# Filler matmuls on the tensor engine during the prologue, and an early Silu activation before the last output copy

A Trainium2 kernel in raw Bass, reviewed for correctness before it was run.

## The reference

~~~python
import numpy as np
import jax
import jax.numpy as jnp
def _softmax(x, axis=-1):
    return jax.nn.softmax(x, axis=axis)
def _gelu(x):
    return jax.nn.gelu(x, approximate=True)
def _silu(x):
    return jax.nn.silu(x)
def _sigmoid(x):
    return jax.nn.sigmoid(x)
def _layernorm(x, axis=-1, eps=1e-05):
    m = jnp.mean(x, axis=axis, keepdims=True)
    v = jnp.var(x, axis=axis, keepdims=True)
    return (x - m) / jnp.sqrt(v + eps)
def _scatter_add(tgt, idx, src, axis=0):
    return tgt.at[idx].add(src)
def _segment_sum(src, seg, n):
    return jax.ops.segment_sum(src, seg, n)
kernel_name = 'mk_seq_postln_d1_jaxref_r8_3904c6'
def setup_inputs(seed: int=0):
    np.random.seed(seed)
    _w = jnp.asarray
    def _L0_attn_setup():
        import jax, jax.numpy as jnp
        import numpy as np
        D_MODEL, N_HEADS, BATCH, SEQ = (128, 16, 2, 256)
        def get_freqs(seq, n_dim):
            inv_freq = 1.0 / 10000.0 ** (jnp.arange(0, n_dim, 2, dtype=jnp.float32) / n_dim)
            pos = jnp.arange(seq, dtype=jnp.float32)
            return pos[:, None] * inv_freq[None, :]
        def rope(x, freq):
            cos = jnp.cos(freq)[None, :, None, :]
            sin = jnp.sin(freq)[None, :, None, :]
            x1, x2 = (x[..., ::2], x[..., 1::2])
            r1 = x1 * cos - x2 * sin
            r2 = x1 * sin + x2 * cos
            return jnp.stack([r1, r2], axis=-1).reshape(x.shape)
        key = jax.random.key(seed)
        ks = jax.random.split(key, 5)
        w_scale = 0.01
        return {'x': jax.random.normal(ks[0], (BATCH, SEQ, D_MODEL), dtype=jnp.float32), 'qw': jax.random.normal(ks[1], (D_MODEL, D_MODEL), dtype=jnp.float32) * w_scale, 'kw': jax.random.normal(ks[2], (D_MODEL, D_MODEL), dtype=jnp.float32) * w_scale, 'vw': jax.random.normal(ks[3], (D_MODEL, D_MODEL), dtype=jnp.float32) * w_scale, 'ow': jax.random.normal(ks[4], (D_MODEL, D_MODEL), dtype=jnp.float32) * w_scale}
    _L0_attn_in = _L0_attn_setup()
    def _L0_ffn_setup():
        import jax, jax.numpy as jnp
        import numpy as np
        B, S, D, F, E, K = (4, 256, 128, 512, 4, 2)
        key = jax.random.key(seed)
        k = jax.random.split(key, 6)
        x = jax.random.normal(k[0], (B, S, D), jnp.float32)
        router_w = jax.random.normal(k[1], (D, E), jnp.float32) * D ** (-0.5)
        router_b = jnp.zeros((E,), jnp.float32)
        w1 = jax.random.normal(k[2], (E, D, F), jnp.float32) * 0.02
        w3 = jax.random.normal(k[3], (E, D, F), jnp.float32) * 0.02
        w2 = jax.random.normal(k[4], (E, F, D), jnp.float32) * 0.02
        return {'x': x, 'router_w': router_w, 'router_b': router_b, 'w1': w1, 'w3': w3, 'w2': w2}
    _L0_ffn_in = _L0_ffn_setup()
    _d = {'L0_attn_x': _L0_attn_in['x'], 'L0_attn_qw': _L0_attn_in['qw'], 'L0_attn_kw': _L0_attn_in['kw'], 'L0_attn_vw': _L0_attn_in['vw'], 'L0_attn_ow': _L0_attn_in['ow'], 'L0_ffn_router_w': _L0_ffn_in['router_w'], 'L0_ffn_router_b': _L0_ffn_in['router_b'], 'L0_ffn_w1': _L0_ffn_in['w1'], 'L0_ffn_w3': _L0_ffn_in['w3'], 'L0_ffn_w2': _L0_ffn_in['w2']}
    _x0 = _d['L0_attn_x']
    _d['L0_attn_x'] = jax.random.normal(jax.random.fold_in(jax.random.key(seed), 1), (2, 1024, 128), dtype=_x0.dtype)
    del _x0
    return _d
def reference(L0_attn_x, L0_attn_qw, L0_attn_kw, L0_attn_vw, L0_attn_ow, L0_ffn_router_w, L0_ffn_router_b, L0_ffn_w1, L0_ffn_w3, L0_ffn_w2):
    def _L0_attn_ref(x, qw, kw, vw, ow):
        import jax, jax.numpy as jnp
        import numpy as np
        D_MODEL, N_HEADS, BATCH, SEQ = (128, 16, 2, 256)
        def get_freqs(seq, n_dim):
            inv_freq = 1.0 / 10000.0 ** (jnp.arange(0, n_dim, 2, dtype=jnp.float32) / n_dim)
            pos = jnp.arange(seq, dtype=jnp.float32)
            return pos[:, None] * inv_freq[None, :]
        def rope(x, freq):
            cos = jnp.cos(freq)[None, :, None, :]
            sin = jnp.sin(freq)[None, :, None, :]
            x1, x2 = (x[..., ::2], x[..., 1::2])
            r1 = x1 * cos - x2 * sin
            r2 = x1 * sin + x2 * cos
            return jnp.stack([r1, r2], axis=-1).reshape(x.shape)
        batch, seq, dim = x.shape
        n_heads = N_HEADS
        n_dim = dim // n_heads
        Q = (x @ qw).astype(jnp.float32).reshape(batch, seq, n_heads, n_dim)
        K = (x @ kw).astype(jnp.float32).reshape(batch, seq, n_heads, n_dim)
        V = (x @ vw).astype(jnp.float32).reshape(batch, seq, n_heads, n_dim)
        freq = get_freqs(seq, n_dim)
        Q = rope(Q, freq)
        K = rope(K, freq)
        Q = jnp.transpose(Q, (0, 2, 1, 3))
        K = jnp.transpose(K, (0, 2, 1, 3))
        V = jnp.transpose(V, (0, 2, 1, 3))
        scale = jnp.sqrt(jnp.float32(n_dim))
        score = jnp.einsum('bhqd,bhkd->bhqk', Q, K) / scale
        causal = jnp.tril(jnp.ones((1, 1, seq, seq), dtype=jnp.float32))
        score = score - 10000000000.0 * (1.0 - causal)
        score = score - jnp.max(score, axis=-1, keepdims=True)
        weights = jax.nn.softmax(score, axis=-1)
        attn = jnp.einsum('bhqk,bhkd->bhqd', weights, V)
        merged = jnp.transpose(attn, (0, 2, 1, 3)).reshape(batch, seq, dim)
        return (merged @ ow).astype(x.dtype)
    def _L0_ffn_ref(x, router_w, router_b, w1, w3, w2):
        import jax, jax.numpy as jnp
        import numpy as np
        B, S, D, F, E, K = (4, 256, 128, 512, 4, 2)
        b, s, d = x.shape
        T = b * s
        e = router_w.shape[1]
        xf = x.reshape(T, d)
        logits = xf @ router_w + router_b
        probs = jax.nn.softmax(logits, axis=-1)
        top_p, top_i = jax.lax.top_k(probs, K)
        top_p = top_p / jnp.sum(top_p, axis=-1, keepdims=True)
        gates = jnp.zeros((T, e), xf.dtype).at[jnp.arange(T)[:, None], top_i].add(top_p)
        h = jax.nn.silu(jnp.einsum('td,edf->etf', xf, w1)) * jnp.einsum('td,edf->etf', xf, w3)
        expert_out = jnp.einsum('etf,efd->etd', h, w2)
        out = jnp.einsum('te,etd->td', gates, expert_out)
        return out.reshape(b, s, d)
    x = L0_attn_x
    x = _layernorm(x + _L0_attn_ref(x, L0_attn_qw, L0_attn_kw, L0_attn_vw, L0_attn_ow), axis=-1)
    x = _layernorm(x + _L0_ffn_ref(x, L0_ffn_router_w, L0_ffn_router_b, L0_ffn_w1, L0_ffn_w3, L0_ffn_w2), axis=-1)
    return x
_drawn_inputs = setup_inputs
def setup_inputs(seed=0):
    import zlib
    import numpy as np
    out = dict(_drawn_inputs(seed))
    spreads = {'L0_ffn_router_b': (0.0, 0.8)}
    factors = {'L0_attn_qw': 8.0,
     'L0_attn_kw': 8.0,
     'L0_attn_vw': 8.0,
     'L0_attn_ow': 8.0,
     'L0_ffn_router_w': 8.0,
     'L0_ffn_w1': 6.408,
     'L0_ffn_w3': 6.392,
     'L0_ffn_w2': 6.372}
    for name, (base, spread) in spreads.items():
        noise = np.random.default_rng([zlib.crc32(name.encode()), seed]).standard_normal(out[name].shape)
        drawn = base * np.exp(spread * noise) if base else spread * noise
        out[name] = jnp.asarray(drawn.astype(out[name].dtype))
    for name, factor in factors.items():
        out[name] = (out[name] * factor).astype(out[name].dtype)
    return out
~~~

## The kernel before

This version passed the check below.

Parts that the change does not touch are left out, as marked.

~~~python
from contextlib import ExitStack
import numpy as np
import concourse.bass as bass
from concourse import mybir
F32 = mybir.dt.float32
F32R = mybir.dt.float32r
BF16 = mybir.dt.bfloat16
ALU = mybir.AluOpType
ACT = mybir.ActivationFunctionType
AX = mybir.AxisListType
P = 128
B, S, D = 2, 1024, 128
H = 16
DH = D // H
E, F = 4, 512
T = B * S
EPS = 1e-5
GH = 4
QD = P // GH
NG = H // GH
GROUPS = B * NG
CH = 512
NC = S // CH
CHUNKS = T // CH
TI = CH // P
NPR = 2
HR = P // NPR
QB = P // NPR
NB = CH // QB
KT = S // P
PARTS = 3
PRODUCTS = 6
Q_AT = ((2, 5, 1), (1, 6, 4), (0, 1, 1))
K_AT = ((0, 3, 1), (3, 6, 2), (4, 5, 1))
KROWS = PRODUCTS * DH
QROWS = KROWS + PARTS
MASKED = -1e30
LOWEST = -3e38
FT = F // P
UNITS = E * FT
def s_width(j, half):
    return min(CH, QB * (j + 1) - half * CH)
S_UNITS = [(j // NB, prs, j, half) for j in range(S // QB) for half in range(j // NB + 1)
           for prs in (((0, 1),) if NPR * s_width(j, half) <= CH else ((0,), (1,)))]
def t_off(c, kt):
    return P * max(0, kt - TI * c)
def t_heads(c, kt):
    return 2 if CH - t_off(c, kt) > CH // 2 else GH
T_TILES = [(c, kt) for c in range(NC) for kt in range(TI * (c + 1))]
T_UNITS = [(c, kt, h) for c, kt in T_TILES for h in range(GH // t_heads(c, kt))]
T_END = [sum(u[:2] in T_TILES[:t + 1] for u in T_UNITS) for t in range(len(T_TILES))]
NS = len(S_UNITS)
NT = len(T_UNITS)
SEG_S = [sum(u[0] == c for u in S_UNITS) for c in range(NC)]
SEG_T = [sum(u[0] == c for u in T_UNITS) for c in range(NC)]
NPV = len(T_TILES)
SB = 3
TB = 2
HB = 4
PB = 4
C_STEPS = 16
C_AT = [2 + 16 * r // 14 for r in range(C_STEPS)]
PROJ_FIRST = 4
PROJ_AT = (5, 9)
V_AT = 3
T_AT, PV_AT = (25, 27, 28, 30, 31, 33), (31, 33, 35, 37)
LATE_STEPS = 7
LATE_AT = [(0, at) for at in (2, 4, 6, 8, 14, 16, 18, 20, 22, 24, 29, 32, 36)] \
    + [(1, at) for at in (2, 4, 6, 8, 10, 12, 14, 16, 18, 21, 24, 27, 30, 33, 36)]
assert len(LATE_AT) == LATE_STEPS * 4
S_LATE, S_EARLY = 0, 2
MROWS_AT, MROWS0_AT = 2, 9
PV_LAG, PV_LAG_LAST = 2, 3
E_LAST = 3
WARM = (CH - QB, CH - QB, P)
RES_FROM = 2
def stage_plan(with_s, with_t):
    s_units = S_UNITS if with_s else []
    t_units = [(u, 0) for u in T_UNITS[T_END[0]:]] if with_t else []
    def s_work(units):
        return sum(60 + len(prs) * s_width(j, half) for _, prs, j, half in units)
    def t_work(units):
        return sum(60 + t_heads(c, kt) * (CH - t_off(c, kt)) for (c, kt, _), _ in units)
    plan = []
    done_s = 0
    if not with_t:
        for unit in s_units:
            if done_s in PROJ_AT:
                plan.append(("P", PROJ_FIRST + 2 + PROJ_AT.index(done_s)))
            if done_s == V_AT:
                plan.append(("V", CHUNKS - 1))
            if done_s in T_AT:
                plan.append(("T", *T_UNITS[T_AT.index(done_s)], 1))
            if done_s in PV_AT:
                plan.append(("PV", 0, PV_AT.index(done_s), 1))
            plan.append(("S", *unit))
            done_s += 1
            if done_s == SEG_S[0] + 3:
                plan.append(("MROWS", 0))
        return [(*step, 0) if step[0] == "MROWS" else step for step in plan + [("OCOPY", 0, 1), ("END",)]]
    lag = PV_LAG_LAST
    def pv(t):
        c, kt = T_TILES[t]
        return [("PV", c, kt, 0)] + ([("OCOPY", c, 0)] if kt == TI * (c + 1) - 1 else [])
    for x, ((c, kt, h), ahead) in enumerate(t_units):
        at = T_UNITS.index((c, kt, h)) + NT * ahead
        plan.append(("T", c, kt, h, ahead))
        if not with_s and at in C_AT:
            plan.append(("C", C_AT.index(at)))
        part = min(1, t_work(t_units[S_LATE:x + 1]) / max(1, t_work(t_units[S_LATE:len(t_units) - S_EARLY])))
        while done_s < len(s_units) and s_work(s_units[:done_s + 1]) <= part * s_work(s_units):
            plan.append(("S", *s_units[done_s]))
            done_s += 1
        if with_t and at - lag + 1 in T_END:
            plan += pv(T_END.index(at - lag + 1))
        if with_t and at == MROWS_AT:
            plan.append(("MROWS", NC - 1))
        if with_s and with_t and at == MROWS0_AT:
            plan.append(("MROWS", 0))
    assert done_s == len(s_units)
    if not with_s:
# ... lines 122 to 126 left out
    uses = iter(range(len(plan)))
    return [(*step, next(uses)) if step[0] == "MROWS" else step for step in plan]
STEADY_ORDER = "sstsmtssspsttssspssttssppssttsspmssttsspssttsspssttssspssttsspssttsspsttpp"
FIRST_ORDER = "ssssmsssssssststsstsstsssttsspssttsspmsttssspssttsspssttsspssttppp"
def steady_plan(order, done=0):
    s_units, small = iter(S_UNITS), iter([("MROWS", NC - 1), ("MROWS", 0)])
    t_units = iter([(*u, 0) for u in T_UNITS[T_END[done]:]] + [(*u, 1) for u in T_UNITS[:T_END[0]]])
    tiles, use, plan = iter(T_TILES[done + 1 if done else 0:]), iter(range(len(order))), []
# ... lines 135 to 147 left out
PROLOGUE = stage_plan(True, False)
STEADY = steady_plan(STEADY_ORDER)
assert [sum(x[0] == k for x in STEADY) for k in ("S", "T", "PV", "MROWS")] == [NS, NT, NPV, 2]
FIRST = steady_plan(FIRST_ORDER, done=TI - 1)
LAST = stage_plan(False, True)
STAGES = [PROLOGUE, FIRST] + [STEADY] * (GROUPS - 2) + [LAST]
JOBS = [(s, step) for s, plan in enumerate(STAGES) for step in plan if step[0] in ("S", "MROWS")]
JOB = {x: i for i, x in enumerate(JOBS)}
NJOBS = len(JOBS)
LAST_JOBS = sum(s < GROUPS for s, _ in JOBS)
def last_score(s, c):
    return JOB[s, ("S", *S_UNITS[sum(SEG_S[:c + 1]) - 1])]
PIECE = 3 * E * F // (GROUPS - 2)
assert NPV % PB == 0
W2_LAG = 3
EO_STEP = FT - 1 + W2_LAG
TR_STEP = EO_STEP + UNITS - FT + 3
STAT_STEP = TR_STEP
VAR_STEP = STAT_STEP + 2
RSTD_STEP = VAR_STEP + 1
Z_STEP = RSTD_STEP + 1
RDEN_STEP = 9
HEAD = Z_STEP + 1 - UNITS
PE_NEXT = {1: 3, 6: 10, 8: 13, 14: 18}
DVE_NEXT = {0: 1, 1: 3, 2: 4, 3: 5, 5: 8, 7: 11, 9: 13, 10: 14, 11: 15, 13: 17, 14: 18}
ACT_NEXT = {7: 11, 8: 12, 12: 16}
POOL_NEXT = {3: 6}
def next_steps(n, i, table):
    at = i * UNITS + n
    return [(ch, r) for ch in range(1, CHUNKS) for r, step in table.items() if (ch - 1) * UNITS + step == at]
assert C_STEPS <= UNITS and STAT_STEP < EO_STEP + 1 + UNITS
def transformer_block(nc, x_tok, x_feat, qw, kw, vw, ow, router_w, router_b, w_all,
                      cos_t, sin_t, ident_d, mask_d, tri_d, out):
    nc.disable_value_cache = True
    ctx = ExitStack()
    with ctx:
        def sb(name, shape, dt=F32):
            return ctx.enter_context(nc.sbuf_tensor(name, shape, dt))
        def sem(name):
            return ctx.enter_context(nc.semaphore(name))
        def ps(name, *banks):
            return ctx.enter_context(nc.psum_tensor(name, [P, *banks, CH], F32))
        low = [ps(f"bank{i}") for i in range(2)]
        t_bank = [ps(f"t_bank{i}", 2) for i in range(TB)]
        o_bank, small_bank = ps("o_bank"), ps("small_bank")
        bank = [*low, *(t[:, i, :] for t in t_bank for i in range(2)), o_bank, small_bank]
        job_bank = [low[0], low[1], small_bank]
        def halves(ch, e):
# ... lines 196 to 199 left out
        q_dram = nc.dram_tensor("q_scratch", (B * H * DH, PRODUCTS, S), BF16).ap()
        k_dram = nc.dram_tensor("k_scratch", (B * H * DH, PRODUCTS, S), BF16).ap()
        z_dram = nc.dram_tensor("zeros", (PARTS, S), BF16).ap()
        g_dram = nc.dram_tensor("gate_scratch", (CHUNKS, E, CH), F32).ap()
        den_dram = nc.dram_tensor("den_scratch", (B, H, S), F32).ap()
        rden_dram = nc.dram_tensor("rden_scratch", (B, H, S), F32).ap()
        turns_sb = sb("turns_sb", [P, 2, S])
        cos_sb, sin_sb = turns_sb[:, 0, :], turns_sb[:, 1, :]
        ident, ident_b = sb("ident", [P, P]), sb("ident_b", [P, P], BF16)
        tri = sb("tri", [P, 2, E * E])
        wqk = sb("wqk", [P, 4, D])
        wv, wo = sb("wv", [P, D]), sb("wo", [P, D])
        rw, rb = sb("rw", [P, E]), sb("rb", [P, E])
        xT = sb("xT", [P, T])
        x_res = sb("x_res", [P, T // P, D])
        w_raw = sb("w_raw", [P, PIECE])
# ... lines 216 to 219 left out
        q_flat = [sb(f"q_op{u}", [P, NPR * S], F32R) for u in range(2)]
        q_op = [flat[:, :].bitcast(BF16).rearrange("p (c k i q) -> p c k i q", c=NC, i=2, q=QB) for flat in q_flat]
        k_flat = [sb(f"k_op{u}", [P, NPR * S // 2], F32R) for u in range(2)]
        k_op = [flat[:, :].bitcast(BF16).rearrange("p (r t) -> p r t", r=NPR) for flat in k_flat]
        v_op = [sb(f"v_op{u}", [P, KT, GH, QD]) for u in range(2)]
        num = sb("num", [P, PB, GH, CH])
        early = num[:, 0:PB - 1, :, :].rearrange("p i h t -> p (i h t)").bitcast(BF16)\
            .rearrange("p (n r t) -> p n r t", n=2 * CHUNKS, r=PARTS)
        x_slots = x_res[:, :, :].rearrange("p i d -> p (i d)").rearrange("p (n t) -> p n t", t=CH)
        late_turn = [(x_slots[:, 0, :], x_slots[:, 1, :]), (x_slots[:, 2, :], x_slots[:, 3, :]),
                     (by_cos[:, 0, :], by_sin[:, 0, :]), (by_cos[:, 1, :], by_sin[:, 1, :])]
        late_third = roped[:, :, :].rearrange("p n t -> p (n t)").bitcast(BF16).rearrange("p (n t) -> p n t", t=CH)
        def rope_part(n, r):
            if n < 2 * NC:
                return early[:, n, r, :]
            if r == PARTS - 1:
                return late_third[:, n - PROJ_FIRST, :]
            return late_turn[n - PROJ_FIRST][1].bitcast(BF16)[:, r * CH:(r + 1) * CH]
        maxima = sb("maxima", [P, 2, NPR, S // QB])
        neg_max, rest = sb("neg_max", [P, NPR, NB]), sb("rest", [P, NPR, NB])
        max_part = [sb(f"max_part{c}", [P, PARTS, NPR, NB], BF16) for c in range(NC)]
        max_rows = [sb(f"max_rows{c}", [NPR * PARTS * NB, P], BF16) for c in range(NC)]
        o_sb = [sb(f"o_sb{i}", [P, S]) for i in range(2)]
        o_all, rden_all, den_sb = xT, sb("rden_all", [P, T]), sb("den_sb", [P, B, P])
        v_tok = sb("v_tok", [P, T // P, D])
        mg_t, x1_w, x1_tw, resid = (sb(n, [P, CH]) for n in ("mg_t", "x1_w", "x1_tw", "resid"))
        causal, masked_s = resid, (x1_tw, mg_t, x1_w)
        x1_hi = [q_flat[0][:, ch * CH:(ch + 1) * CH] for ch in range(CHUNKS)]
        x1_lo = [k_flat[ch // 2][:, ch % 2 * CH:(ch % 2 + 1) * CH] for ch in range(CHUNKS)]
        stats, y_stats = (sb(n, [P, TI, 6]) for n in ("stats", "y_stats"))
        mv, y_mv = (sb(n, [P, TI, 2]) for n in ("mv", "y_mv"))
        veps, rstd, y_veps, y_rstd = (sb(n, [P, TI]) for n in ("veps", "rstd", "y_veps", "y_rstd"))
        minus_half = sb("minus_half", [P, TI])
        logits = sb("logits", [P, TI, E])
        gt, ge = sb("gt", [P, TI, E, E]), sb("ge", [P, TI, E, E])
        rank, chosen = sb("rank", [P, TI, E]), sb("chosen", [P, TI, E])
        top, gate_w, second = sb("top", [P, TI]), sb("gate_w", [P, TI, E]), sb("second", [P, TI])
        gates, gates_t = sb("gates", [P, E, TI]), sb("gates_t", [E * TI, P])
        hid_hi, hid_lo = q_flat[1][:, :].rearrange("p (n t) -> p n t", n=HB), sb("hid_lo", [P, HB, CH], F32R)
        hid, silu_sb, gated = num[:, 0, :, :], num[:, 1, 0:2, :], num[:, 1, 2:4, :]
        sum_t = num[:, 2, 0, :]
        z_sb = num[:, 2, 1, :].rearrange("p (i d) -> p i d", i=TI)
        gate_rows = [turns_sb[:, :, :].rearrange("p n (h t) -> p (n h) t", t=CH), num[:, 3, :, :]]
        ld_v, ld_res, ld_small = (sem(n) for n in ("ld_v", "ld_res", "ld_small"))
        ld_proj = [sem(f"ld_proj_{x}") for x in "qk"]
        ld_tab = [sem(f"ld_tab{c}") for c in range(NC)]
        ld_x = [sem(f"ld_x{ch}") for ch in range(CHUNKS)]
        ld_w = sem("ld_w")
        zeros_stored = sem("zeros_stored")
        ops_filled = sem("ops_filled")
        q_loaded = [[sem(f"q_loaded{u}{c}") for c in range(NC)] for u in range(2)]
        k_loaded = [[sem(f"k_loaded{u}{c}") for c in range(NC)] for u in range(2)]
        v_laid = [sem(f"v_laid{u}") for u in range(2)]
        rot_ready, proj_ready, turned, roped_ready, rest_ready = (sem(n) for n in (
            "rot_ready", "proj_ready", "turned", "roped_ready", "rest_ready"))
        part_ready = [sem(f"part_ready{r}") for r in range(PARTS)]
        late_turned, late_step, late_ready = sem("late_turned"), sem("late_step"), sem("late_ready")
        parts_stored = [[sem(f"parts_stored{i}{x}") for x in "qk"] for i in range(CHUNKS)]
        v_proj, v_cleared, v_copied = (sem(n) for n in ("v_proj", "v_cleared", "v_copied"))
        job_ready, job_read = sem("job_ready"), sem("job_read")
        t_ready, t_exped = sem("t_ready"), sem("t_exped")
        masked, pv_done, o_copied = sem("masked"), sem("pv_done"), sem("o_copied")
        heads_in = [[sem(f"heads_in{b}{i}") for i in range(2)] for b in range(B)]
        den_stored = [[sem(f"den_stored{b}{i}") for i in range(2)] for b in range(B)]
        den_loaded, den_turned, rden_stored, rden_loaded = ([sem(f"{n}{b}") for b in range(B)] for n in (
            "den_loaded", "den_turned", "rden_stored", "rden_loaded"))
        max_split, max_joined, split_step, ident_cast = sem("max_split"), sem("max_joined"), sem("split_step"), sem("ident_cast")
        rows_loaded = [sem(f"rows_loaded{c}") for c in range(NC)]
        dve_step = sem("dve_step")
        w_split, w_hi_done, causal_cleared = sem("w_split"), sem("w_hi_done"), sem("causal_cleared")
# ... lines 290 to 305 left out
        def load_q(eng, n, u, c):
            for h in range(GH):
                pr, i = divmod(h, 2)
                at = (n * GH + h) * DH
                eng.dma_start(q_op[u][i * HR:i * HR + KROWS, c, pr * NB:(pr + 1) * NB, i, :],
                              q_dram[at:at + DH, :, c * CH:(c + 1) * CH].rearrange("d r t -> (d r) t"))\
                    .then_inc(q_loaded[u][c], 16)
                if n > 1 and pr == 0:
                    eng.dma_start(q_op[u][i * HR + KROWS:i * HR + QROWS, c, :, i, :], z_dram)\
                        .then_inc(q_loaded[u][c], 16)
# ... lines 316 to 322 left out
        def _(sp):
            sp.dma_start(wqk[:, 0, :], qw).then_inc(ld_proj[0], 16)
            sp.dma_start(xT[0:P // 2, 0:CH], x_feat[0:P // 2, 0:CH]).then_inc(ld_x[0], 16)
            for ch in range(1, CHUNKS):
                sp.dma_start(xT[:, ch * CH:(ch + 1) * CH], x_feat[:, ch * CH:(ch + 1) * CH]).then_inc(ld_x[ch], 16)
                if ch == 1:
                    sp.dma_start(wv[:, :], vw).then_inc(ld_v, 16)
                    load_table(sp, 1)
            sp.sem_inc(out_stored, 16)
            sp.wait_ge(causal_cleared, 1)
            for dst, src in ((ident[:, :], ident_d), (causal[:, CH - QB:CH], mask_d)):
                sp.dma_start(dst, src).then_inc(ld_small, 16)
            sp.wait_ge(ops_filled, 1)
            sp.dma_start(z_dram, q_op[0][0:PARTS, 0, 0:NB, :, :].rearrange("p k i q -> p (k i q)"))\
                .then_inc(zeros_stored, 16)
            def store(n):
                ch, is_k = divmod(n, 2)
                b, c = divmod(ch, NC)
                dram = k_dram if is_k else q_dram
                for part, (first, end, step) in enumerate((Q_AT, K_AT)[is_k]):
# ... lines 343 to 380 left out
            def gather_heads(n):
                b, g = divmod(n, NG)
                sp.wait_ge(o_copied, 1 + NC * (n + 1))
                for h in range(GH):
                    at = g * QD + h * DH
# ... lines 386 to 466 left out
        def _(pool):
# ... lines 468 to 502 left out
            pool.memset(k_op[1][:, :, :], 1.0).then_inc(ops_filled, 1)
            pool.memset(minus_half[:, :], -0.5).then_inc(ops_filled, 1)
            def lay_v(g, b, u):
                pool.tensor_copy(v_op[u][:, :, :, 0:DH],
# ... lines 507 to 558 left out
            pool.wait_ge(v_cleared, 4)
            pool.wait_ge(v_copied, NC)
            lay_v(0, 0, 0)
            stage(PROLOGUE, -1, 0)
            for n in range(GROUPS - 1):
                stage(STAGES[n + 1], n, 1 - n % 2, split=n > 0)
            def between(ch, r, first=False):
                if r == 3:
                    pool.wait_ge(c_var, ch + 1)
                    pool.tensor_tensor(rstd[:, :], veps[:, :], minus_half[:, :], ALU.pow).then_inc(c_rstd, 1)
            def experts(ch, n):
                if 1 <= n <= UNITS and not (ch == CHUNKS - 1 and n == UNITS):
# ... lines 571 to 575 left out
                if n == RSTD_STEP:
                    pool.wait_ge(f_var, ch + 1)
                    pool.tensor_tensor(y_rstd[:, :], y_veps[:, :], minus_half[:, :], ALU.pow).then_inc(f_rstd, 1)
            pool.wait_ge(ops_filled, 5)
            stage(LAST, GROUPS - 1, 0)
            for n in range(E_LAST, HEAD):
                experts(0, n)
# ... lines 583 to 594 left out
        def _(act):
            act.dma_start(wqk[:, 2, :], kw).then_inc(ld_proj[1], 16)
            act.dma_start(xT[P // 2:P, 0:CH], x_feat[P // 2:P, 0:CH]).then_inc(ld_x[0], 16)
            load_table(act, 0)
            for credit in (c_hi, o_copied):
# ... lines 600 to 606 left out
            def copy_v(ch):
                act.wait_ge(v_proj, ch + 1)
                act.activation(v_tok[:, ch * TI:(ch + 1) * TI, :].rearrange("p k d -> p (k d)"),
                               bank[2][:, :], ACT.Copy).then_inc(v_copied, 1)
            def second_part(n):
                act.wait_ge(rest_ready, n + 1)
# ... lines 613 to 616 left out
            def copy_turns(n):
                act.wait_ge(proj_ready, n + 1)
                pair, at = 3 + 2 * (n % 2), n - PROJ_FIRST
                act.activation(late_turn[at][0], bank[pair][:, :], ACT.Copy)
                act.activation(late_turn[at][1], bank[pair + 1][:, :], ACT.Copy).then_inc(late_turned, 1)
            for n in range(2):
                first_part(n)
# ... lines 624 to 632 left out
            act.wait_ge(ld_small, 16 * 2)
            act.activation(ident_b[:, :], ident[:, :], ACT.Copy).then_inc(ident_cast, 1)
            copy_turns(5)
            copy_v(3)
            act.wait_ge(roped_ready, PROJ_FIRST)
            copy_turns(6)
            copy_turns(7)
            for ch in range(NC):
                for stored in parts_stored[ch]:
                    act.wait_ge(stored, PARTS * 16)
            act.sem_inc(t_exped, TB)
            def stage(plan, n, split=False):
                scale = float(DH) ** -0.5
                for step in plan:
                    if split and step == ("T", 1, 0, 0, 0):
                        act.wait_ge(ld_w, n * 16)
                        act.activation(w_hi[:, bass.ds((n - 1) * PIECE, PIECE)], w_raw[:, :], ACT.Copy)\
                            .then_inc(w_hi_done, 1)
                    if step[0] == "T":
                        _, c, kt, h, ahead = step
                        k = NT * (n + ahead) + T_UNITS.index((c, kt, h))
                        t = NPV * ahead + T_TILES.index((c, kt))
                        off, heads = t_off(c, kt), t_heads(c, kt)
                        act.wait_ge(t_ready, k + 1)
                        if h == 0:
                            act.wait_ge(pv_done, NPV * n + t + 1)
                        each = heads // 2
                        act.activation(num[:, t % PB, :, off:CH].rearrange("p (k i) t -> p i k t", i=2)[:, :, h:h + each, :],
                                       t_bank[k % TB][:, :, 0:each * (CH - off)]
                                       .rearrange("p i (k t) -> p i k t", k=each),
                                       ACT.Exp, scale=scale).then_inc(t_exped, 1)
                    if step[0] == "OCOPY":
                        _, c, ahead = step
                        act.wait_ge(pv_done, PB + NPV * (n + ahead) + (TI if c == 0 else NPV))
                        g = n + ahead
                        if g > 1 and c == 0:
                            act.wait_ge(heads_in[(g - 2) // NG][g % 2], 16 * GH * ((g - 2) % NG // 2 + 1))
                            act.wait_ge(den_stored[(g - 2) // NG][g % 2], 16 * ((g - 2) % NG // 2 + 1))
                        act.activation(o_sb[g % 2][:, c * CH:(c + 1) * CH], o_bank[:, :], ACT.Copy).then_inc(o_copied, 1)
                        if RES_FROM <= n < RES_FROM + CHUNKS and c == 0:
                            ch = n - RES_FROM
                            if ch == 0:
                                for stored in parts_stored[NC]:
                                    act.wait_ge(stored, PARTS * 16)
                            act.dma_start(x_res[:, ch * TI:(ch + 1) * TI, :],
                                          x_tok[ch * CH:(ch + 1) * CH, :].rearrange("(t p) d -> p t d", p=P))\
                                .then_inc(ld_res, 16)
                    if step[0] == "C" and step[1] == 12:
                        between(0, 0, 0, step[1])
                    if step[0] == "E":
                        experts_hi(0, step[1])
                        experts_silu(0, step[1])
            for n in range(-1, GROUPS - 1):
                stage(STAGES[n + 1], n, split=n > 0)
            def between(ch, b, c, r):
                turns = bank[7]
                if r == 7:
                    act.wait_ge(c_x1t, 1 + ch + 1)
                    act.activation(x1_hi[ch], turns[:, :], ACT.Copy).then_inc(c_hi, 1)
                if r == 8:
                    act.wait_ge(c_log, 1 + ch)
                    act.wait_ge(c_lo, 1 + ch + 1)
                    act.wait_ge(f_y, (ch - 1) * E + 1)
                    act.activation(x1_tw[:, :], turns[:, :], ACT.Copy).then_inc(c_x1s, 1)
# ... lines 697 to 706 left out
            def experts_silu(ch, n):
                if n < UNITS:
                    act.wait_ge(f_ab, ch * UNITS + n + 1)
                    act.wait_ge(f_hid, ch * UNITS + n + 1)
                    act.activation(silu_sb[:, n % 2, :], bank[2 * (n % 2)][:, :], ACT.Silu).then_inc(f_silu, 1)
            stage(LAST, GROUPS - 1)
            def both(n, i):
                if n >= UNITS:
# ... lines 715 to 719 left out
                for ch, r in next_steps(n, i, ACT_NEXT):
                    between(ch, ch // NC, ch % NC, r)
            for n in range(E_LAST, HEAD):
                both(n, 0)
# ... lines 724 to 733 left out
        def _(dve):
            dve.memset(causal[:, 0:CH - QB], 0.0).then_inc(causal_cleared, 1)
            for credit in (c_lo, c_done, c_x1, c_top, f_z):
                dve.sem_inc(credit, 1)
# ... lines 738 to 755 left out
            def turns_of(n):
                c = n // 2 % NC
                cols = slice(c * CH, (c + 1) * CH)
                pair = 3 + 2 * (n % 2)
# ... lines 760 to 795 left out
            def stage(plan, s):
# ... lines 797 to 799 left out
                for step in plan:
                    if step[0] == "S":
                        _, c, prs, j, half = step
                        width = s_width(j, half)
                        if s > 0 and c not in seen:
                            seen.add(c)
                            dve.wait_ge(max_split, NC * (s - 1) + c + 1)
                        job = JOB[s, step]
                        dve.wait_ge(job_ready, job + 1)
# ... lines 809 to 850 left out
            def between(ch, r, first=False):
                C_CHAIN = 1 + 2 * TI + 12
# ... lines 853 to 920 left out
                if r == 14:
                    dve.wait_ge(g_turned, ch + 1)
                    dve.wait_ge(g_stored, 16 * ch)
                    dve.tensor_copy(gates_t[:, :], bank[7][0:E * TI, 0:P]).then_inc(g_copied, 1)
            def experts(ch, n):
                if n < UNITS:
# ... lines 927 to 937 left out
                if n >= EO_STEP and (n - EO_STEP) % FT == 0 and n < EO_STEP + UNITS:
# ... lines 939 to 943 left out
                    for k, half in enumerate(halves(ch, e)):
                        dve.tensor_tensor(gated[:, e % 2, half], bank[4 + e % 2][:, half], gate_rows[ch % 2][:, e, half],
                                          ALU.mult).then_inc(f_eo, 1)
                if n > EO_STEP and (n - EO_STEP) % FT == 1 and n < EO_STEP + 1 + UNITS:
                    e = (n - EO_STEP) // FT
                    for k, half in enumerate(halves(ch, e)):
# ... lines 950 to 954 left out
                if n in (STAT_STEP, STAT_STEP + 1):
                    for i in range(TI // 2 * (n - STAT_STEP), TI // 2 * (n - STAT_STEP + 1)):
                        k = i * P // halves(ch, E - 1)[0].stop
                        if i * P == halves(ch, E - 1)[k].start:
                            dve.wait_ge(f_tr, ch + 1 + k)
                        dve.bn_stats(y_stats[:, i, :], bank[6 + k][:, i * D:(i + 1) * D]).then_inc(f_step, 1)
                if (ch, n) == (0, RDEN_STEP):
                    turn_den(B - 1)
                if n == VAR_STEP:
                    variance(f_step, ch * (2 * TI), f_var, y_stats, y_mv, y_veps)
                if n == Z_STEP:
                    dve.wait_ge(out_stored, ch * 16 + 16)
                    dve.wait_ge(f_rstd, ch + 1)
                    for k, half in enumerate(halves(ch, E - 1)):
                        normalise(lambda i: bank[6 + k][:, i * D:(i + 1) * D], lambda i: z_sb[:, i, :], f_z,
                                  y_mv, y_rstd, range(half.start // P, half.stop // P))
            dve.wait_ge(ld_small, 16 * 6)
            dve.wait_ge(ld_res, 16 * CHUNKS)
            stage(LAST, GROUPS)
            for n in range(E_LAST, HEAD):
                experts(0, n)
# ... lines 976 to 987 left out
        def _(pe):
            pe.wait_ge(causal_cleared, 1)
            for width in WARM:
                pe.matmul(o_bank[:, 0:width], causal[:, 0:P], causal[:, 0:width], start=True, stop=True)
            for credit in (c_y, c_log, c_x1t):
                pe.sem_inc(credit, 1)
            def project(n):
# ... lines 995 to 1001 left out
                for turn in range(2):
                    if ch == 0:
                        pe.wait_ge(rot_ready if turn else ld_proj[is_k], is_k + 1 if turn else 16)
                    ins = pe.matmul(bank[3 + 2 * (n % 2) + turn][:, :], wqk[:, 2 * is_k + turn, :],
                                    xT[:, ch * CH:(ch + 1) * CH], start=True, stop=True)
                ins.then_inc(proj_ready, 1)
            def project_v(ch):
                if ch == 0:
                    pe.wait_ge(ld_v, 16)
                else:
                    pe.wait_ge(ld_x[ch], 16)
                    pe.wait_ge(v_copied, ch)
                for i in range(TI):
                    ins = pe.matmul(bank[2][:, i * D:(i + 1) * D],
                                    xT[:, ch * CH + i * P:ch * CH + (i + 1) * P], wv[:, :], start=True, stop=True)
                ins.then_inc(v_proj, 1)
            for n in range(3):
                project(n)
            project_v(0)
            project(3)
            project_v(1)
            project(4)
            project_v(2)
            project(5)
            pe.sem_inc(pv_done, PB)
            def stage(plan, s, u, turn_u):
                n = s - 1
                v = 1 - u
                seen = set()
                def once(semaphore, value, key):
                    if key not in seen:
                        seen.add(key)
                        pe.wait_ge(semaphore, value)
                for step in plan:
                    if step[0] == "S":
                        _, c, prs, j, half = step
                        once(q_loaded[u][c], (16 * GH) + (turn_u - 1) * (16 * (GH + 2)), ("q", c))
                        once(k_loaded[u][half], turn_u * (16 * 2), ("k", half))
                        lo, width = half * CH, s_width(j, half)
                        pe.wait_ge(job_read, JOB[s, step] + 1)
                        for i, pr in enumerate(prs):
                            ins = pe.matmul(ring(s, step)[:, i * width:(i + 1) * width],
                                            q_op[u][:, c, pr * NB + j % NB, :, :].rearrange("p i q -> p (i q)"),
                                            k_op[u][:, pr, lo:lo + width], start=True, stop=True)
                        ins.then_inc(job_ready, 1)
                    if step[0] == "P":
                        project(step[1])
                    if step[0] == "V":
                        project_v(step[1])
                    if plan is PROLOGUE and step == ("T", 0, 0, 0, 1):
                        pe.wait_ge(v_copied, CHUNKS)
                        pe.wait_ge(late_turned, 2 * CHUNKS - PROJ_FIRST)
                    if step[0] == "T":
                        _, c, kt, h, ahead = step
                        w = u if ahead else v
                        k = NT * (n + ahead) + T_UNITS.index((c, kt, h))
                        off, heads = t_off(c, kt), t_heads(c, kt)
                        once(rows_loaded[c], (n + ahead + 1) * (16 * 2), ("m", c, ahead))
                        pe.wait_ge(t_exped, k + 1)
                        each = heads // 2
                        width = CH - off
                        for pr in range(h, h + each):
                            for i in range(2):
                                rows = slice(i * HR, (i + 1) * HR)
                                ins = pe.matmul(t_bank[k % TB][:, i, (pr - h) * width:(pr - h + 1) * width]
                                                .rearrange("p (j q) -> p j q", q=QB),
                                                k_op[w][rows, pr, kt * P:(kt + 1) * P],
                                                q_op[w][rows, c, pr * NB + off // QB:(pr + 1) * NB, i, :],
                                                start=True, stop=True, tile_position=(i * HR, 0))
                        ins.then_inc(t_ready, 1)
                    if step[0] == "PV":
# ... lines 1073 to 1077 left out
                        if kt == 0:
                            pe.wait_ge(o_copied, 1 + NC * g + c)
                        pe.wait_ge(t_exped, TB + NT * g + T_END[t])
                        if kt >= TI * c:
                            pe.wait_ge(masked, NC * TI * g + kt + 1)
                        for h in range(GH):
                            ins = pe.matmul(o_bank[h * QD:(h + 1) * QD, off:CH], v_op[w][:, kt, h, :],
                                            num[:, t % PB, h, off:CH], start=kt == 0, stop=kt == TI * (c + 1) - 1,
                                            tile_position=(0, h * QD))
                        ins.then_inc(pv_done, 1)
                    if step[0] == "MROWS":
                        _, c, use = step
                        g = s if (c == 0 or plan is PROLOGUE) else n
                        if plan is PROLOGUE:
                            pe.wait_ge(ident_cast, 1)
                        pe.wait_ge(max_split, NC * g + c + 1)
                        pe.wait_ge(job_read, JOB[s, step] + (SB if s == GROUPS else 1))
                        pe.matmul(ring(s, step)[0:NPR * PARTS * NB, 0:P],
                                  max_part[c][:, :, :, :].rearrange("p r i j -> p (r i j)"), ident_b[:, :],
                                  start=True, stop=True).then_inc(job_ready, 1)
                    if step[0] == "C":
                        between(0, step[1] - 1, first=True)
                    if step[0] == "E":
                        if step[1] == 0:
# ... lines 1102 to 1106 left out
            def between(ch, r, first=False):
                turns = bank[0] if first else bank[7]
                if r == 14:
                    pe.wait_ge(c_done, 1 + 2 * ch + 2)
                    pe.wait_ge(job_read, SB + NJOBS)
                    pe.transpose(bank[7][0:E * TI, 0:P], gates[:, :, :].rearrange("p e t -> p (e t)"), ident[:, :])\
                        .then_inc(g_turned, 1)
                if r == 1:
# ... lines 1115 to 1117 left out
                    for i in range(TI):
                        ins = pe.matmul(turns[:, i * D:(i + 1) * D], mg_t[:, i * P:(i + 1) * P], wo[:, :],
                                        start=True, stop=True)
                    ins.then_inc(c_y, 1)
                if r == 6:
                    pe.wait_ge(c_x1, 1 + ch + 1)
                    for i in range(TI):
                        ins = pe.transpose(turns[:, i * P:(i + 1) * P], x1_w[:, i * P:(i + 1) * P], ident[:, :])
                    ins.then_inc(c_x1t, 1)
                if r == 8:
# ... lines 1128 to 1183 left out
def kernel(**inputs):
# ... lines 1185 to 1207 left out
    args = [nc.dram_tensor(f"in_{n}", a.shape, mybir.dt.from_np(a.dtype), kind="ExternalInput").ap()
            for n, a in arrays.items()]
    out = nc.dram_tensor("out_tokens", (T, D), F32, kind="ExternalOutput").ap()
# ... lines 1211 to 1214 left out
~~~

## The change

The change keeps the PE array busy through the thin parts of the prologue, so that its clock gate does not fall back to half rate before the first steady stage. It issues throwaway matmuls of `ident` against `xT` into `bank[2]`: two full-width ones before the MROWS step, and a 192-column one before each late S unit. On the scalar engine it also runs a tiny Silu on `minus_half` just before the final OCOPY, so that the switch of activation tables overlaps the wait for the last PV products.

~~~diff
--- before.py
+++ after.py
@@ -72,8 +72,9 @@
 MROWS_AT, MROWS0_AT = 2, 9
 PV_LAG, PV_LAG_LAST = 2, 3
 E_LAST = 3
 WARM = (CH - QB, CH - QB, P)
+FILL_ROWS, FILL_FROM, FILL_WIDTH = 2, 29, QB * 3
 RES_FROM = 2
 def stage_plan(with_s, with_t):
     s_units = S_UNITS if with_s else []
     t_units = [(u, 0) for u in T_UNITS[T_END[0]:]] if with_t else []
@@ -249,8 +250,9 @@
         stats, y_stats = (sb(n, [P, TI, 6]) for n in ("stats", "y_stats"))
         mv, y_mv = (sb(n, [P, TI, 2]) for n in ("mv", "y_mv"))
         veps, rstd, y_veps, y_rstd = (sb(n, [P, TI]) for n in ("veps", "rstd", "y_veps", "y_rstd"))
         minus_half = sb("minus_half", [P, TI])
+        silu_first = sb("silu_first", [P, TI])
         logits = sb("logits", [P, TI, E])
         gt, ge = sb("gt", [P, TI, E, E]), sb("ge", [P, TI, E, E])
         rank, chosen = sb("rank", [P, TI, E]), sb("chosen", [P, TI, E])
         top, gate_w, second = sb("top", [P, TI]), sb("gate_w", [P, TI, E]), sb("second", [P, TI])
@@ -662,8 +664,10 @@
                                        .rearrange("p i (k t) -> p i k t", k=each),
                                        ACT.Exp, scale=scale).then_inc(t_exped, 1)
                     if step[0] == "OCOPY":
                         _, c, ahead = step
+                        if plan is LAST and c == NC - 1:
+                            act.activation(silu_first[:, :], minus_half[:, :], ACT.Silu)
                         act.wait_ge(pv_done, PB + NPV * (n + ahead) + (TI if c == 0 else NPV))
                         g = n + ahead
                         if g > 1 and c == 0:
                             act.wait_ge(heads_in[(g - 2) // NG][g % 2], 16 * GH * ((g - 2) % NG // 2 + 1))
@@ -1031,9 +1035,20 @@
                 def once(semaphore, value, key):
                     if key not in seen:
                         seen.add(key)
                         pe.wait_ge(semaphore, value)
+                def fill(width):
+                    pe.matmul(bank[2][:, 0:width], ident[:, :], xT[:, 0:width], start=True, stop=True)
+                units = 0
                 for step in plan:
+                    if plan is PROLOGUE and step[0] == "MROWS":
+                        pe.wait_ge(v_copied, CHUNKS - 1)
+                        for _ in range(FILL_ROWS):
+                            fill(CH)
+                    if plan is PROLOGUE and step[0] == "S":
+                        units += 1
+                        if units > FILL_FROM:
+                            fill(FILL_WIDTH)
                     if step[0] == "S":
                         _, c, prs, j, half = step
                         once(q_loaded[u][c], (16 * GH) + (turn_u - 1) * (16 * (GH + 2)), ("q", c))
                         once(k_loaded[u][half], turn_u * (16 * 2), ("k", half))
~~~

## The check

The check is the build for the chip, then a run in the instruction-level simulator with its race detector on. The run must end, and the outputs must be finite and agree with the reference within bounds. The ways it can end:

A. it passes
B. a data race: two accesses to the same memory (SBUF, PSUM or DRAM) that nothing orders, a PSUM bank conflict among them
C. a semaphore race: a wait that different increments can meet, or an increment or clear that is not ordered with a wait and can change what the wait sees
D. deadlock or hang: instructions wait on each other for ever, whether the build finds the cycle, the simulator stops, or the run times out
E. NaN or inf turns up in an output or on the way
F. wrong values: finite, but they differ from the reference by more than the check allows
G. a read of memory that was never written or still holds another tile's data, or an access out of bounds
H. the build refuses the kernel: no space, an operand or instruction that the hardware rules do not allow, or a check of the builder such as low-precision accumulation
I. the chip stops the program with an error

## The review, before the run

**Who owns bank[2].** `bank = [*low, *(t[:, i, :] for t in t_bank for i in range(2)), ...]` makes `bank[2]` the same memory as `t_bank[0][:, 0, :]`. In the prologue it has two real users. `project_v` writes it and ACT's `copy_v` reads it. Later the T units with even k write it and ACT's Exp reads it. `fill` is a third writer on PE. PE program order covers its order against other PE writes, so the question is the ACT reads.

**Fill before MROWS.** The guard is `pe.wait_ge(v_copied, CHUNKS - 1)`, which is 3. No credit to `v_copied` is shown, and the waits of `project_v` fit there being none. A value of 3 therefore means that copies 0, 1 and 2 are done.

The V step sits at done_s = 3 and MROWS comes after 15 S units, so `project_v(3)` is already issued and had itself waited for 3. The new wait adds nothing. ACT's `copy_v(3)` comes after `ident_cast` and `copy_turns(5)`, and it may still be reading `bank[2]` when `fill(CH)` overwrites all 512 columns. The T handover uses the right count, `pe.wait_ge(v_copied, CHUNKS)`, but only later. The `job_read` waits come from DVE, and nothing shown ties them to `copy_v(3)`.

**Fills before late S units.** S_UNITS has 12 + 28 = 40 entries, so `units > FILL_FROM` fires for units 30 to 40, at done_s 29 to 39. `T_AT` is (25, 27, 28, 30, 31, 33), with k = 0 to 5.

- k = 2 goes to `t_bank[0]` at done_s 28, columns 0:384 of each bank. One S unit later, the fill for unit 30 writes `bank[2][:, 0:192]` with no wait on `t_exped`.
- The T unit k = 3 waits for `t_exped` ≥ 4. With the credit of TB = 2 that covers only exps 0 and 1. Unit 31's fill is therefore also unordered with exp 2.
- k = 4 goes to `t_bank[0]` at done_s 31. The PV of tile 0 follows and waits for TB + T_END[0] = 4, again only exps 0 and 1. Its `masked` wait concerns tile 0. Unit 32's fill then lands on scores that exp 4 has yet to read.
- PV of tile 2, at done_s 35, waits for TB + 5 = 7 and is the first to cover exp 4. The fills for units 32 to 35 are all exposed.

This is an unordered PE write and ACT read on the same bytes and the same bank and quadrants. The Trainium skill's PSUM page (PSUM — Partial Sum Buffer) says that two engines on one bank and quadrant at once are a collision, with no arbitration. If it were not reported, the Exp would take token features in place of scores and the output would be wrong.

**Operands of fill.** `xT[:, 0:512]` is chunk 0, which `project(0)` already used. `o_all` aliases it, but heads are gathered only in later stages. `ident` arrives on `ld_small`. PE has no shown direct wait for it before the first fill; a wait in `project(7)` may cover it, but those lines are left out. A wait for all four `v_copied` would have covered it, since `copy_v(3)` follows ACT's `ld_small` wait.

**Semaphores.** The fills increment nothing, so no count shifts. The MROWS wait is already met by the time it is reached, so no deadlock arises.

**Silu warm-up.** `silu_first` is 16 bytes per partition, written once and never read. `minus_half` was filled by Pool long before LAST, and the Pool-to-PE-to-ACT chain of `masked` and `pv_done` follows that fill. Copy is in every table set, so OCOPY stays correct.

**Build.** The shapes are legal: fp32 operands, at most 512 columns, one bank, start and stop both set. A tensor of 16 bytes is unlikely to exhaust SBUF.

**Least trusted place:** `fill` into `bank[2]`, both behind `CHUNKS - 1` and between T units with no `t_exped` wait.

A 3%, B 87%, C 1%, D 1%, E 1%, F 4%, G 1%, H 1%, I 1%.

Forecast: B.

## The result

The version failed with a data race.

~~~text
PsumBankConflict: PSUM bank conflict (core 0): PE WRITE(t_bank0) and the earlier Activation READ(t_bank0) both use PSUM bank 2, partitions 0-31, and nothing orders them: the earlier instruction is Activation instruction #25 and engine PE is only synchronized with Activation instructions through #24. Two engines may not access one 2048-byte PSUM bank within the same 32-partition quadrant at the same time, reads included and whether or not their bytes overlap (here partitions 0-127 on Activation and 0-127 on PE): the bank is one single-ported RAM per partition and the hardware does not arbitrate. On trn2 the NEFF runs to completion and NRT reports TRAINIUM_NC_ERROR_TYPE_PSUM_COLLISION (NRT_EXEC_COMPLETED_WITH_ERR, code 1004), a colliding read can return corrupted data and a colliding Activation or DVE write is mostly dropped; measured for every pairing of a PE write, an Activation read or write and a DVE read or write in one block, clean across quadrants and across banks. Order the two with a semaphore wait, or put them on different banks. (neuron-cc's scheduler fences such pairs, in a pass concourse does not run; Tile serializes the accesses to each PSUM bank.)
Prior Instruction I-1097 : ACT Activation wait:S[v_proj]>=4 out=[dt.float32@v_tok_set+1536:[[2048, 128], [1, 512]]] in=[dt.float32@t_bank0_set:[[1024, 128], [1, 512]], 0, 1, 0] func=ActivationFunctionType.Copy  update:S[v_copied]++1
Current Instruction I-3580 :  PE Matmult wait:S[v_copied]>=3 out=[dt.float32@t_bank0_set:[[1024, 128], [1, 512]]] in=[dt.float32@xT_set:[[2048, 128], [1, 512]], dt.float32@ident_set:[[128, 128], [1, 128]]] start_tensor_calc=True stop_tensor_calc=True tile_size=(128, 128) tile_position=(0, 0) 
~~~

## The repair

A later version passed the same check. Against the failing version:

~~~diff
--- before.py
+++ after.py
@@ -67,19 +67,19 @@
 LATE_STEPS = 7
 LATE_AT = [(0, at) for at in (2, 4, 6, 8, 14, 16, 18, 20, 22, 24, 29, 32, 36)] \
     + [(1, at) for at in (2, 4, 6, 8, 10, 12, 14, 16, 18, 21, 24, 27, 30, 33, 36)]
 assert len(LATE_AT) == LATE_STEPS * 4
 S_LATE, S_EARLY = 0, 2
 MROWS_AT, MROWS0_AT = 2, 9
 PV_LAG, PV_LAG_LAST = 2, 3
 E_LAST = 3
 WARM = (CH - QB, CH - QB, P)
-FILL_ROWS, FILL_FROM, FILL_WIDTH = 2, 29, QB * 3
+FILL = 3
 RES_FROM = 2
 def stage_plan(with_s, with_t):
     s_units = S_UNITS if with_s else []
     t_units = [(u, 0) for u in T_UNITS[T_END[0]:]] if with_t else []
     def s_work(units):
         return sum(60 + len(prs) * s_width(j, half) for _, prs, j, half in units)
     def t_work(units):
         return sum(60 + t_heads(c, kt) * (CH - t_off(c, kt)) for (c, kt, _), _ in units)
     plan = []
@@ -1030,30 +1030,23 @@
             pe.sem_inc(pv_done, PB)
             def stage(plan, s, u, turn_u):
                 n = s - 1
                 v = 1 - u
                 seen = set()
                 def once(semaphore, value, key):
                     if key not in seen:
                         seen.add(key)
                         pe.wait_ge(semaphore, value)
-                def fill(width):
-                    pe.matmul(bank[2][:, 0:width], ident[:, :], xT[:, 0:width], start=True, stop=True)
-                units = 0
                 for step in plan:
                     if plan is PROLOGUE and step[0] == "MROWS":
-                        pe.wait_ge(v_copied, CHUNKS - 1)
-                        for _ in range(FILL_ROWS):
-                            fill(CH)
-                    if plan is PROLOGUE and step[0] == "S":
-                        units += 1
-                        if units > FILL_FROM:
-                            fill(FILL_WIDTH)
+                        pe.wait_ge(late_turned, 2 * CHUNKS - PROJ_FIRST - 1)
+                        for _ in range(FILL):
+                            pe.matmul(bank[3][:, :], ident[:, :], xT[:, 0:CH], start=True, stop=True)
                     if step[0] == "S":
                         _, c, prs, j, half = step
                         once(q_loaded[u][c], (16 * GH) + (turn_u - 1) * (16 * (GH + 2)), ("q", c))
                         once(k_loaded[u][half], turn_u * (16 * 2), ("k", half))
                         lo, width = half * CH, s_width(j, half)
                         pe.wait_ge(job_read, JOB[s, step] + 1)
                         for i, pr in enumerate(prs):
                             ins = pe.matmul(ring(s, step)[:, i * width:(i + 1) * width],
                                             q_op[u][:, c, pr * NB + j % NB, :, :].rearrange("p i q -> p (i q)"),
~~~

## Why

**The fault.** `bank` is built from `*low` (two banks), then the two halves of `t_bank[0]`. So `bank[2]` is `t_bank[0][:, 0, :]`. In the prologue `project_v` writes it on PE and `copy_v` reads it on ACT.

`("V", CHUNKS - 1)` enters the plan at `done_s` 3. The prologue's MROWS enters at `SEG_S[0] + 3` = 15. So `project_v(3)` is issued before the fill, and its read by `copy_v(3)` is the fourth increment of `v_copied`.

The new guard is `pe.wait_ge(v_copied, CHUNKS - 1)`, which waits for 3. That proves `copy_v(0)` to `copy_v(2)` done and says nothing of `copy_v(3)`. `project_v(3)` had already waited for the same 3 through `pe.wait_ge(v_copied, ch)`, so the guard adds no order.

`fill(CH)` then overwrites all 512 columns of a bank that `copy_v(3)` may still be reading.

**The message.** The earlier instruction waits on `S[v_proj]>=4` and writes `v_tok_set+1536`, which is 3 × 512, so it is `copy_v(3)`. The later one is a 512-column matmul of `xT` and `ident` that waits on `S[v_copied]>=3`, so it is a `fill(CH)` before MROWS, and by its wait the first of the two.

PE is synchronized "through #24" and the read is #25. In ACT's code `copy_turns(5)` stands directly before `copy_v(3)`. A wait on `late_turned` in `project(7)` would explain #24, but the lines that could show it are left out.

**The repair.**
- The fill moves to `bank[3]`. That bank belongs to the even projections, since `pair = 3 + 2 * (n % 2)`. Its last projection is `project(6)`, issued at `done_s` 5, and `copy_turns(6)` reads it.
- The wait becomes `pe.wait_ge(late_turned, 2 * CHUNKS - PROJ_FIRST - 1)`, which is 3. `copy_turns` runs for n = 4 to 7 and counts once each, so 3 covers `copy_turns(6)`. `copy_turns(7)` reads banks 5 and 6 and does not matter here.
- The first T unit enters at `done_s` 25, so no Exp has yet to read `bank[3]` at MROWS.

This cures the fault: every ACT read of the new bank shown before that point is ordered ahead of the write. The bank change alone would not do, because `v_copied` ≥ 3 does not cover `copy_turns(6)` (not run). With the old bank, a wait for `CHUNKS` would order the reported pair (not run).

**The removed second group.** The repair also drops the 192-column fills before S units 30 to 40. They carried no wait at all. T unit k = 2 is issued to `t_bank[0]` at `done_s` 28. The fill for unit 30 follows at `done_s` 29, while PE's latest wait on `t_exped`, `pe.wait_ge(t_exped, k + 1)` = 3 with a credit of `TB` = 2, covers only exp 0.

By the code shown this is a second unordered write, and it falls on scores that exp 2 needs. No run shows it, because the tool stopped at the first conflict. Correcting only the MROWS wait would most likely have exposed it next (not run).

**Not involved.** The `silu_first` activation stays in the passing version. Changing `FILL_ROWS` 2 to `FILL` 3 only sets how many filler matmuls run.

**Not settled.** The run does not show how likely the overlap is in time. Lines of `project` that may hold further waits are left out too.

## On a chip

Yes, if the fill overlaps the read in time or lands before it, which no run shows. The Trainium skill's PSUM page states that a PE write and a ScalarE read on one bank and quadrant at once are not arbitrated, raise `PSUM_COLLISION` and mostly give the reader wrong data. By the code, a fill that landed wholly before `copy_v(3)` would put the features of `xT`'s first chunk in place of the last chunk of V.

## The review in hindsight

The forecast was right, and its first-named place is the pair in the tool's message. The deciding step was to resolve `bank[2]` to `t_bank[0][:, 0, :]`, list its users, and turn the wait into copies: "A value of 3 therefore means that copies 0, 1 and 2 are done." Placing `project_v(3)` at `done_s` 3, ahead of MROWS at 15, then showed that a fourth read could still be outstanding.

The review also counted out the fills between T units. The repair removes those fills, but the failing run never reached them, so that part stands on the code alone.

On `ident`, the review left open whether PE was ordered behind its load. The message that PE is synchronized through #24, together with `copy_turns(5)` standing directly before `copy_v(3)` and after ACT's `ld_small` wait, suggests that it was. That could not be read from the printed code before the run.

## What to carry to other kernels

A throwaway matmul is still a PSUM write: list every other engine that reads or writes its bank, under every alias, and for each find the wait that covers its last access before the filler. Turn a threshold such as `CHUNKS - 1` into the numbered reads it proves done, and compare that with the producers already issued at that point of the plan. Check that a filler placed between real producer steps is ordered against their readers, since PE program order does not cover another engine's reads. When a filler changes bank, check its wait again against every reader of the new bank.
